# A change to a kernel

A Trainium2 kernel in raw Bass. Each change is traced through the code before it is run; then its result is given, and at the end why.

## The inputs

The reference program's inputs, by name, type and shape:

~~~text
x: float32 [12500, 128]
src: int32 [412500]
dst: int32 [412500]
edge_attr_64: float32 [412500, 64]
edge_weight: float32 [412500]
L0_gnn_W_msg_w: float32 [128, 192]
L0_gnn_W_msg_b: float32 [128]
L0_gnn_W_msg2_w: float32 [128, 128]
L0_gnn_W_msg2_b: float32 [128]
L0_gnn_W_apply_w: float32 [128, 256]
L0_gnn_W_apply_b: float32 [128]
L1_gnn_W_self: float32 [128, 128]
L1_gnn_b_self: float32 [128]
L1_gnn_W_nb: float32 [128, 128]
L1_gnn_b_nb: float32 [128]
L1_gnn_gamma: float32 [128]
L1_gnn_beta: float32 [128]
~~~

## The kernel

This version passes the check below.

~~~python
import concourse.bass as bass
from concourse import mybir
from contextlib import ExitStack
F32 = mybir.dt.float32
BF16 = mybir.dt.bfloat16
I32 = mybir.dt.int32
ALU = mybir.AluOpType
ACT = mybir.ActivationFunctionType
AX = mybir.AxisListType
ds = bass.ds
P = 128
N = 12500
E = 412500
DE = 64
G = 4
TILES_SB = 32
T = -(-E // (P * TILES_SB)) * TILES_SB
EP = T * P
NG = T // G
NBODY = NG // 8
NPOOL = T // TILES_SB
NTF, NREST = divmod(N, P)
NBATCH = -(-(N + P) // (P * G))
NT = NBATCH * G
NP = NT * P
LEN = EP // P
BIG = 3.4028234e38
LN_EPS = 1e-5
NORM_EPS = 1e-9
FILLS = -(-T // 512)
WS = ["wn", "wa1", "w2", "wa2", "wself", "wnb"]
BS = ["b_msg", "b2", "b_apply", "b_self", "b_nb", "gamma", "beta"]
def gnn(nc, x, edge_t, src_ring, dst_halo, dst_tiles, tile_base, weight_flat, mats, we, rows, out):
    p_table = nc.dram_tensor("p_table", (NP, P), F32, kind="Internal").ap()
    h_table = nc.dram_tensor("h_table", (NP, P), F32, kind="Internal").ap()
    ht_rows = nc.dram_tensor("ht_rows", (NBATCH * P, G * P), F32, kind="Internal").ap()
    self_rows = nc.dram_tensor("self_rows", (NP, P), F32, kind="Internal").ap()
    coef_flat = [nc.dram_tensor(n, (EP,), F32, kind="Internal").ap() for n in ("inv_flat", "alpha_flat")]
    with ExitStack() as ctx:
        def sb(name, shape, dt=F32):
            return ctx.enter_context(nc.sbuf_tensor(name, shape, dt))
        def sem(name):
            return ctx.enter_context(nc.semaphore(name))
        acc = sb("acc", [P, NP])
        xq = sb("xq", [P, NT, P])
        work = sb("work", [P, (10 * G + T // P + 1) * P])
        dloc = sb("dloc", [P, T])
        coef = sb("coef", [P, T])
        base = sb("base", [1, T], I32)
        rows_ring = sb("rows_ring", [P, 8 * G, P])
        idx = sb("idx", [P, 2, 4 * G], I32)
        onehot = sb("onehot", [P, 2, G * P])
        wmat = sb("wmat", [P, len(WS), P])
        we_sb = sb("we_sb", [P, P])
        brow = sb("brow", [P, len(BS), P])
        ident = sb("ident", [P, P])
        iota = sb("iota", [P, P])
        ones_b = sb("ones_b", [P, P], BF16)
        bias3 = sb("bias3", [P, 4, P], BF16)
        onec = sb("onec", [P, 1])
        zeroc = sb("zeroc", [P, 1])
        eps = sb("eps", [P, 1])
        stat6 = sb("stat6", [P, NT, 6])
        mean = sb("mean", [P, NT])
        var = sb("var", [P, NT])
        sc_a = sb("sc_a", [P, NT])
        sc_b = sb("sc_b", [P, NT])
        keep = sb("keep", [P, 4])
        rowk = sb("rowk", [1, 4 * P])
        w = {n: wmat[:, i, :] for i, n in enumerate(WS)}
        b = {n: brow[:, i, :] for i, n in enumerate(BS)}
        bias_at = {n: i for i, n in enumerate(("b_msg", "b2", "b_apply", "b_sn"))}
        def bias_rows(n):
            return bias3[:, bias_at[n]:bias_at[n] + 1, :].to_broadcast([P, G, P])
        def over4(n):
            return brow[:, BS.index(n):BS.index(n) + 1, :].to_broadcast([P, G, P])
        def four(ap):
            return ap.rearrange("p (t f) -> p t f", f=P)
        def flat(ap):
            return ap.rearrange("p t f -> p (t f)")
        def tiles(ap):
            return [ap[:, t * P:(t + 1) * P] for t in range(G)]
        def batch(c):
            return ds(c * (G * P), G * P)
        def q_rows(c):
            return xq[:, ds(c * G, G), :]
        def q_tile(c, t):
            return flat(xq[:, ds(c * G + t, 1), :])
        def u_tile(c, t):
            return acc[:, ds(c * (G * P) + t * P, P)]
        def of_tile(arr, c, t):
            return arr[:, ds(c * G + t, 1)]
        def scan_arrays(room):
            halo = room[:, 0:LEN + 2].bitcast(I32)
            eq = room[:, 3 * LEN + 2:3 * LEN + 2 + (LEN + 2) // 2].bitcast(BF16)[:, 0:LEN + 1]
            return halo, room[:, 0:LEN], room[:, LEN + 2:2 * LEN + 2], room[:, 2 * LEN + 2:3 * LEN + 2], eq
        cnt_arrays = scan_arrays(acc)
        soft_arrays = scan_arrays(flat(xq[:, :, :]))
        place = [work[:, 512 * n:512 * n + 512] for n in range(10)]
        stage = four(work[:, 10 * 512:])
        wgt = work[:, 10 * 512:10 * 512 + LEN]
        ef_ring, z_sb, m1t_sb, m2_sb = work[:, 0:2048], place[4:6], place[6:8], place[8:10]
        ring4 = [rows_ring[:, 4 * n:4 * n + 4, :] for n in range(6)]
        normed0, ht0, p_out = ring4[0:2], [flat(r) for r in ring4[2:4]], [flat(r) for r in ring4[4:6]]
        rest, split = flat(rows_ring[:, 24:28, :]), flat(rows_ring[:, 28:30, :]).bitcast(BF16)
        ht_in, sums_in, normed1, h2_out = place[0:2] + place[4:6], place[2:4], place[4:6], place[6:10]
        h2_in, h2t, self_out = place[8:10], place[0:2], place[4:6]
        squares, self_in, fin = place[6:8] + place[2:4], place[4:6] + place[8:10], place[0:2]
        banks = [ctx.enter_context(nc.psum_tensor(f"bank{i}", [P, G * P], F32)) for i in range(8)]
        ps_z, ps_m1t, ps_m2, ps_agg = banks[0:2], banks[2:4], banks[4:6], banks[6:8]
        ps_nb = banks[2:6]
        names = """weights_loaded counts_in_loaded soft_in_loaded tile_arrays_loaded pad_zeroed constants_made
            vector_order pool_order pool_turns vector_turns
            bias_ready var0_ready root0_ready normed0_ready normed0_turned ht0_ready p_in_psum p_ready
            ends_ready ends_turned ends_read carry_ready carry_turned carry_read
            less_max_ready exp_ready scalars_ready scalars_stored
            scalars_staged scalars_turned coef_filled sums_zeroed0 ring_zeroed dloc_ready x_reloaded
            counts_made z_in_psum z_ready m1t_in_psum m1t_ready m2_in_psum m2_ready onehot0_ready sums0_in_psum sums0_added
            x1_sums_copied x1_in_psum x1_added var1_ready root1_ready normed1_ready h2_ready sums_zeroed1
            h2_turned h2t_ready self_in_psum self_ready
            onehot1_ready sums1_in_psum sums1_added
            squares_ready norms_in_psum norm_root_ready nb_sums_copied nb_in_psum u_ready
            unit_arg_ready unit_root_ready var2_ready root2_ready centred_ready scaled_ready fin_ready""".split()
        S = {n: sem(n) for n in names}
        pair_names = "ht_stored p_stored h2_loaded self_stored out_stored edges_loaded idx0_loaded idx1_loaded"
        S2 = {n: [sem(f"{n}_{h}") for h in range(2)] for n in pair_names.split()}
        S2 |= {n: [sem(f"{n}_{h}") for h in range(4)] for n in ("ht_loaded", "h2_stored", "self_loaded")}
        s_x = [sem(f"x_loaded_{n}") for n in range(4)]
        s_rows = [[sem(f"rows{layer}_gathered_{k}") for k in range(8)] for layer in range(2)]
        s_idx = [S2["idx0_loaded"], S2["idx1_loaded"]]
        block = ctx.enter_context(nc.Block())
        def later(c, lag=1):
            return not isinstance(c, int) or c >= lag
        def each(eng, count, body):
            body(0)
            with eng.Fori(1, count) as c:
                body(c)
        def rounds(eng, body, slots, lag=0):
            for c in range(slots):
                body(c, c, 0)
            with eng.Fori(1, NBATCH // slots) as i:
                for h in range(slots):
                    body(slots * i + h, h, i)
            for c in range(NBATCH // slots * slots, NBATCH + lag):
                body(c, c % slots, c // slots)
        def pairs(eng, body, lag=0):
            rounds(eng, body, 2, lag)
        def used(slots, h):
            return (NBATCH - 1 - h) // slots + 1
        def has(c, lag=0):
            return not isinstance(c, int) or 0 <= c - lag < NBATCH
        def before(c, h, i):
            return c - 1, 1 - h, (i if h else i - 1)
        def bodies(eng, body, between=()):
            between = dict(between)
            body(0)
            at = 1
            for stop in [*sorted(between), NBODY]:
                if stop > at:
                    with eng.Fori(at, stop) as i:
                        body(i)
                at = stop
                if stop in between:
                    between[stop]()
            body(NBODY)
        def live(i, k, lag):
            return not isinstance(i, int) or 0 <= 8 * i + k - lag < NG
        class Order:
            def __init__(self, eng, s):
                self.eng, self.s, self.start, self.n = eng, s, 0, 0
            def link(self, ins):
                self.n += 1
                ins.then_inc(self.s, 1)
                self.eng.wait_ge(self.s, self.start + self.n)
            def rounds(self, body, slots):
                start = self.start + self.n
                def counted(c, h, i):
                    self.start, self.n = start + c, 0
                    body(c, h, i)
                    assert self.n == 1
                rounds(self.eng, counted, slots)
                self.start, self.n = start + NBATCH, 0
        STRIDE = 8
        at_step = [1 + STRIDE * (n + 1) for n in range(11)]
        parts = [0, 24, 48, 72, NTF]
        @block.sync
        def _(sp):
            def tiled(table, t0, t1):
                return table[t0 * P:t1 * P, :].rearrange("(t p) f -> p t f", p=P)
            def table_rows(table, c):
                return table[ds(c * (G * P), G * P), :].rearrange("(t p) f -> p t f", p=P)
            sp.dma_start(cnt_arrays[0], dst_halo).then_inc(S["counts_in_loaded"], 16)
            sp.dma_start(xq[:, 0:parts[1], :], tiled(x, 0, parts[1])).then_inc(s_x[0], 16)
            sp.dma_start(brow[:, :, :].rearrange("p k f -> p (k f)"), rows.partition_broadcast(P)).then_inc(S["weights_loaded"], 16)
            for n in range(1, 4):
                sp.dma_start(xq[:, parts[n]:parts[n + 1], :], tiled(x, parts[n], parts[n + 1])).then_inc(s_x[n], 16)
            sp.wait_ge(S["pad_zeroed"], 2)
            sp.dma_start(xq[0:NREST, NTF, :], x[NTF * P:N, :]).then_inc(s_x[3], 16)
            sp.dma_start(wmat[:, :, :], mats.rearrange("k p f -> p k f")).then_inc(S["weights_loaded"], 16)
            sp.dma_start(we_sb[0:DE, :], we).then_inc(S["weights_loaded"], 16)
            sp.dma_start(dloc[:, :].bitcast(I32), dst_tiles).then_inc(S["tile_arrays_loaded"], 16)
            sp.dma_start(coef[:, :].bitcast(I32), tile_base.partition_broadcast(P)).then_inc(S["tile_arrays_loaded"], 16)
            sp.dma_start(base[0:1, :], tile_base.rearrange("(a t) -> a t", a=1)).then_inc(S["tile_arrays_loaded"], 16)
            def store_p(c, h, i):
                if has(c):
                    sp.wait_ge(S["ht0_ready"], c + 1)
                    sp.dma_start(ht_rows[ds(c * P, P), :], ht0[h]).then_inc(S2["ht_stored"][h], 16)
                if has(c, 1):
                    c, h, i = before(c, h, i)
                    sp.wait_ge(S["p_ready"], c + 1)
                    sp.dma_start(table_rows(p_table, c), four(p_out[h])).then_inc(S2["p_stored"][h], 16)
            pairs(sp, store_p, lag=1)
            def store_scalars(n):
                sp.wait_ge(S["scalars_ready"], n + 1)
                tot = (cnt_arrays, soft_arrays)[n][3]
                sp.dma_start(coef_flat[n].rearrange("(p l) -> p l", p=P), tot).then_inc(S["scalars_stored"], 16)
            def stage_scalars(n):
                whole = T // P
                sp.wait_ge(S["scalars_stored"], 16 * n + 16)
                sp.dma_start(stage[:, 0:whole, :], coef_flat[n][0:whole * P * P].rearrange("(b t e) -> t b e", t=P, e=P)).then_inc(S["scalars_staged"], 16)
                sp.dma_start(stage[0:T - whole * P, whole, :], coef_flat[n][whole * P * P:EP].rearrange("(t e) -> t e", e=P)).then_inc(S["scalars_staged"], 16)
            def load_idx(layer, half, h, free):
                if free is not None:
                    sp.wait_ge(free, 4 * half - 4)
                sp.dma_start(idx[:, h, :], src_ring[ds(half, 1), :, :].rearrange("a p t -> (a p) t")).then_inc(s_idx[layer][h], 16)
            def loads0(i):
                for h in range(2):
                    half = 2 * i + h
                    if later(i):
                        load_idx(0, half, h, S["z_ready"])
                    for c in range(2):
                        chunk = 2 * half + c
                        if later(chunk, 2):
                            sp.wait_ge(S["z_in_psum"], 2 * chunk - 2)
                        sp.dma_start(ef_ring[0:DE, c * 1024:(c + 1) * 1024],
                                     edge_t[ds(chunk, 1), :, :].rearrange("a p t -> (a p) t")).then_inc(S2["edges_loaded"][c], 16)
            def load_soft():
                sp.wait_ge(S["coef_filled"], FILLS)
                sp.dma_start(soft_arrays[0], dst_halo).then_inc(S["soft_in_loaded"], 16)
                sp.dma_start(wgt, weight_flat.rearrange("(p l) -> p l", p=P)).then_inc(S["soft_in_loaded"], 16)
            def reload_x():
                sp.wait_ge(S["pad_zeroed"], 3)
                for n in range(4):
                    sp.dma_start(xq[:, parts[n]:parts[n + 1], :], tiled(x, parts[n], parts[n + 1])).then_inc(S["x_reloaded"], 16)
                sp.dma_start(xq[0:NREST, NTF, :], x[NTF * P:N, :]).then_inc(S["x_reloaded"], 16)
            for h in range(2):
                load_idx(0, h, h, None)
            store_scalars(0)
            stage_scalars(0)
            sp.wait_ge(S["ring_zeroed"], 1)
            loads0(0)
            at = 1
            for stop, what in ((2, load_soft), (at_step[-1] + 1, lambda: store_scalars(1)), (at_step[-1] + 5, reload_x), (NPOOL, None)):
                with sp.Fori(at, stop) as i:
                    loads0(i)
                at = stop
                if what:
                    what()
            def load_ht(c, h, i):
                if later(c, 4):
                    sp.wait_ge(S["x1_in_psum"], c - 3)
                elif h < 2:
                    sp.wait_ge(S["z_in_psum"], NG)
                else:
                    sp.wait_ge(S["m1t_in_psum"], NG)
                sp.dma_start(ht_in[h], ht_rows[ds(c * P, P), :]).then_inc(S2["ht_loaded"][h], 16)
            rounds(sp, load_ht, 4)
            sp.wait_ge(S["sums0_added"], T)
            stage_scalars(1)
            for h in range(2):
                load_idx(1, h, h, None)
            def store_h2(c, h, i):
                sp.wait_ge(S["h2_ready"], c + 1)
                sp.dma_start(table_rows(h_table, c), four(h2_out[h])).then_inc(S2["h2_stored"][h], 16)
            rounds(sp, store_h2, 4)
            for h in range(4):
                sp.wait_ge(S2["h2_stored"][h], 16 * used(4, h))
            def beside1(c, h, i):
                if has(c):
                    if later(c, 2):
                        sp.wait_ge(S["h2_turned"], c - 1)
                    sp.dma_start(four(h2_in[h]), table_rows(h_table, c)).then_inc(S2["h2_loaded"][h], 16)
                if has(c, 2):
                    sp.wait_ge(S["self_ready"], c - 1)
                    sp.dma_start(table_rows(self_rows, c - 2), four(self_out[h])).then_inc(S2["self_stored"][h], 16)
                if later(c):
                    for half in range(2):
                        load_idx(1, 2 * c + half, half, S["sums1_in_psum"])
            pairs(sp, beside1, lag=2)
            with sp.Fori(NBATCH + 2, NPOOL) as i:
                for h in range(2):
                    load_idx(1, 2 * i + h, h, S["sums1_in_psum"])
            for h in range(2):
                sp.wait_ge(S2["self_stored"][h], 16 * used(2, h))
            def load_self(c, h, i):
                if later(c, 4):
                    sp.wait_ge(S["u_ready"], c - 3)
                sp.dma_start(four(self_in[h]), table_rows(self_rows, c)).then_inc(S2["self_loaded"][h], 16)
            rounds(sp, load_self, 4)
            def store_out(c, h, i):
                sp.wait_ge(S["fin_ready"], c + 1)
                if isinstance(c, int) and (c + 1) * G > NTF:
                    for t in range(c * G, NTF):
                        sp.dma_start(out[t * P:(t + 1) * P, :], four(fin[h])[:, t - c * G, :]).then_inc(S2["out_stored"][h], 16)
                    sp.dma_start(out[NTF * P:N, :], four(fin[h])[0:NREST, NTF - c * G, :]).then_inc(S2["out_stored"][h], 16)
                else:
                    sp.dma_start(table_rows(out, c), four(fin[h])).then_inc(S2["out_stored"][h], 16)
            pairs(sp, store_out)
            extra = NTF - NTF // G * G
            for h in range(2):
                sp.wait_ge(S2["out_stored"][h], 16 * (used(2, h) + (extra if (NBATCH - 1) % 2 == h else 0)))
        @block.gpsimd
        def _(pool):
            pool.memset(xq[:, NTF:NT, :], 0.0).then_inc(S["pad_zeroed"], 1)
            pool.memset(we_sb[:, :], 0.0).then_inc(S["pad_zeroed"], 1)
            pool.memset(ident[:, :], 0.0).then_inc(S["pool_order"], 1)
            pool.iota(iota[:, :], [[1, P]], base=0, channel_multiplier=0,
                      allow_small_or_imprecise_dtypes=True).then_inc(S["constants_made"], 1)
            pool.memset(ones_b[:, :], 1.0).then_inc(S["constants_made"], 1)
            pool.memset(onec[:, :], 1.0).then_inc(S["constants_made"], 1)
            pool.memset(eps[:, :], LN_EPS).then_inc(S["constants_made"], 1)
            pool.memset(zeroc[:, :], 0.0).then_inc(S["constants_made"], 1)
            pool.wait_ge(S["pool_order"], 1)
            pool.affine_select(out=ident[:, :], in_=ident[:, :], compare_op=ALU.not_equal, fill=1.0,
                               base=0, pattern=[[-1, P]], channel_multiplier=1).then_inc(S["constants_made"], 1)
            pool.memset(ef_ring, 0.0).then_inc(S["ring_zeroed"], 1)
            def gather(layer, table, i):
                for h in range(2):
                    pool.wait_ge(s_idx[layer][h], 16 * i + 16)
                    pool.sem_inc(S["pool_turns"], 1)
                    for k in range(4):
                        for j in range(G):
                            pool.indirect_dma_start(
                                out=rows_ring[:, 16 * h + G * k + j, :], out_offset=None, in_=table[:, :],
                                in_offset=bass.IndirectOffsetOnAxis(ap=idx[:, h, G * k + j:G * k + j + 1], axis=0),
                            ).then_inc(s_rows[layer][4 * h + k], 16)
            pool.wait_ge(S["bias_ready"], 1)
            for h in range(2):
                pool.wait_ge(S2["p_stored"][h], 16 * used(2, h))
                pool.wait_ge(S2["ht_stored"][h], 16 * used(2, h))
            each(pool, NPOOL, lambda i: gather(0, p_table, i))
            with pool.Fori(0, NBATCH) as c:
                pool.wait_ge(S["x1_sums_copied"], c + 1)
                pool.sem_inc(S["pool_turns"], 1)
                pool.tensor_copy(acc[:, batch(c)], zeroc[:, :].to_broadcast([P, G * P])).then_inc(S["sums_zeroed1"], 1)
            for h in range(4):
                pool.wait_ge(S2["h2_stored"][h], 16 * used(4, h))
            each(pool, NPOOL, lambda i: gather(1, h_table, i))
            with pool.Fori(0, NBATCH) as c:
                pool.wait_ge(S["centred_ready"], c + 1)
                pool.sem_inc(S["pool_turns"], 1)
                u4 = four(acc[:, batch(c)])
                pool.tensor_tensor(u4, u4, over4("gamma"), ALU.mult).then_inc(S["scaled_ready"], 1)
        @block.scalar
        def _(act):
            act.wait_ge(S["constants_made"], 6)
            act.wait_ge(S["var0_ready"], 1)
            act.activation(sc_a[:, :], var[:, :], ACT.Sqrt, bias=eps[:, :]).then_inc(S["root0_ready"], 1)
            def table_p(c, h, i):
                if has(c):
                    act.wait_ge(S["normed0_turned"], c + 1)
                    if later(c, 2):
                        act.wait_ge(S["p_in_psum"], c - 1)
                        act.wait_ge(S2["ht_stored"][h], 16 * i)
                    act.activation(ht0[h], ps_z[h][:, :], ACT.Relu).then_inc(S["ht0_ready"], 1)
                if has(c, 1):
                    c, h, i = before(c, h, i)
                    act.wait_ge(S["p_in_psum"], c + 1)
                    if later(c, 2):
                        act.wait_ge(S2["p_stored"][h], 16 * i)
                    act.activation(p_out[h], ps_m1t[h][:, :], ACT.Copy).then_inc(S["p_ready"], 1)
            pairs(act, table_p, lag=1)
            def fill(n):
                for q in range(FILLS):
                    act.wait_ge(S["scalars_turned"], n * FILLS + q + 1)
                    width = min(512, T - 512 * q)
                    act.activation(coef[:, 512 * q:512 * q + width], ps_m1t[q % 2][:, 0:width], ACT.Copy).then_inc(S["coef_filled"], 1)
            act.wait_ge(S["counts_made"], 1)
            at0, at1 = 2 * LEN + 2, 3 * LEN + 2
            for a, b_ in ((0, at0), (at1, NP)):
                act.activation(acc[:, a:b_], zeroc[:, :].to_broadcast([P, b_ - a]), ACT.Copy).then_inc(S["sums_zeroed0"], 1)
            act.wait_ge(S["dloc_ready"], 1)
            act.wait_ge(S["scalars_stored"], 16)
            act.activation(acc[:, at0:at1], zeroc[:, :].to_broadcast([P, at1 - at0]), ACT.Copy).then_inc(S["sums_zeroed0"], 1)
            fill(0)
            def layer0(i):
                for k in range(8):
                    if live(i, k, 1):
                        g, slot = 8 * i + k - 1, (k + 1) % 2
                        act.wait_ge(S["m1t_in_psum"], g + 1)
                        if later(g, 2):
                            act.wait_ge(S["m2_in_psum"], g - 1)
                        act.activation(m1t_sb[slot], ps_m1t[slot][:, :], ACT.Relu).then_inc(S["m1t_ready"], 1)
                    if live(i, k, 2):
                        g, slot = 8 * i + k - 2, k % 2
                        act.wait_ge(S["m2_in_psum"], g + 1)
                        if later(g, 2):
                            act.wait_ge(S["sums0_in_psum"], g - 1)
                        act.activation(m2_sb[slot], ps_m2[slot][:, :], ACT.Relu).then_inc(S["m2_ready"], 1)
            def exponentials():
                act.wait_ge(S["less_max_ready"], 1)
                act.activation(wgt, wgt, ACT.Exp).then_inc(S["exp_ready"], 1)
            bodies(act, layer0, {at_step[4]: exponentials})
            def copy_sums(copied, read):
                def body(c, h, i):
                    if later(c, 2):
                        act.wait_ge(read, c - 1)
                    act.activation(sums_in[h], acc[:, batch(c)], ACT.Copy).then_inc(copied, 1)
                pairs(act, body)
            act.wait_ge(S["z_in_psum"], NG)
            act.wait_ge(S["sums0_added"], T)
            copy_sums(S["x1_sums_copied"], S["x1_in_psum"])
            fill(1)
            act.wait_ge(S["var1_ready"], 1)
            act.activation(sc_a[:, :], var[:, :], ACT.Sqrt, bias=eps[:, :]).then_inc(S["root1_ready"], 1)
            def table_h2(c, h, i):
                act.wait_ge(S["normed1_ready"], c + 1)
                if later(c, 4):
                    act.wait_ge(S2["h2_stored"][h], 16 * i)
                act.activation(h2_out[h], normed1[h % 2], ACT.Relu).then_inc(S["h2_ready"], 1)
            rounds(act, table_h2, 4)
            def self_part(c, h, i):
                act.wait_ge(S["h2_turned"], c + 1)
                if later(c, 2):
                    act.wait_ge(S["self_in_psum"], c - 1)
                act.activation(h2t[h], ps_m1t[h][:, :], ACT.Copy).then_inc(S["h2t_ready"], 1)
                act.wait_ge(S["self_in_psum"], c + 1)
                if later(c, 2):
                    act.wait_ge(S2["self_stored"][h], 16 * i)
                act.activation(self_out[h], ps_m2[h][:, :], ACT.Copy).then_inc(S["self_ready"], 1)
            pairs(act, self_part)
            act.wait_ge(S["sums1_added"], T)
            def norms(c, h, i):
                if later(c, 4):
                    act.wait_ge(S["norms_in_psum"], c - 3)
                act.activation(squares[h], acc[:, batch(c)], ACT.Square).then_inc(S["squares_ready"], 1)
            rounds(act, norms, 4)
            act.wait_ge(S["norms_in_psum"], NBATCH)
            act.activation(sc_a[:, :], ps_z[0][:, 0:NT], ACT.Sqrt).then_inc(S["norm_root_ready"], 1)
            copy_sums(S["nb_sums_copied"], S["nb_in_psum"])
            act.wait_ge(S["unit_arg_ready"], 1)
            act.activation(sc_b[:, :], sc_b[:, :], ACT.Sqrt).then_inc(S["unit_root_ready"], 1)
            act.wait_ge(S["var2_ready"], 1)
            act.activation(sc_a[:, :], sc_a[:, :], ACT.Sqrt, bias=eps[:, :]).then_inc(S["root2_ready"], 1)
        @block.vector
        def _(dve):
            order = Order(dve, S["vector_order"])
            link = order.link
            def row_stats(src, c):
                dve.sem_inc(S["vector_turns"], 1)
                for t in range(G):
                    ins = dve.bn_stats(flat(stat6[:, ds(c * G + t, 1), :]), src(c, t))
                return ins
            def mean_and_var():
                me, se, mo, so = (stat6[:, :, n] for n in (1, 2, 4, 5))
                link(dve.tensor_tensor(mean[:, :], me, mo, ALU.subtract))
                link(dve.tensor_tensor(mean[:, :], mean[:, :], mean[:, :], ALU.mult))
                link(dve.scalar_tensor_tensor(var[:, :], mean[:, :], P / 4.0, se, ALU.mult, ALU.add))
                link(dve.tensor_tensor(var[:, :], var[:, :], so, ALU.add))
                link(dve.tensor_scalar(var[:, :], var[:, :], 1.0 / P, None, ALU.mult))
                link(dve.tensor_tensor(mean[:, :], me, mo, ALU.add))
                link(dve.tensor_scalar(mean[:, :], mean[:, :], 0.5, None, ALU.mult))
            def normalise(dst, src, c, scale):
                for t in range(G):
                    ins = dve.tensor_scalar(dst(t), src(c, t), of_tile(mean, c, t), of_tile(scale, c, t), ALU.subtract, ALU.mult)
                return ins
            link(dve.memset(rowk[:, :], 0.0))
            dve.wait_ge(S["constants_made"], 6)
            carries = [0]
            def scan(dst, mask, data, op0, op1, initial, back):
                way = slice(None, None, -1) if back else slice(None)
                link(dve.tensor_tensor_scan(dst[:, way], mask[:, way], data[:, way], initial, op0, op1))
            def carried_scan(dst, mask, data, op0, op1, initial, back):
                scan(dst, mask, data, op0, op1, initial, back)
                carries[0] += 1
                n = carries[0]
                end = dst[:, 0:1] if back else dst[:, LEN - 1:LEN]
                link(dve.tensor_copy(keep[:, 2:3], end))
                dve.sem_inc(S["ends_ready"], 1)
                dve.wait_ge(S["ends_turned"], n)
                link(dve.tensor_copy(rowk[0:1, 0:2 * P], ps_z[0][0:1, 0:2 * P]))
                dve.sem_inc(S["ends_read"], 1)
                ends, flags = rowk[0:1, 0:P], rowk[0:1, P:2 * P]
                if op0 == ALU.min:
                    link(dve.tensor_scalar(flags, flags, 2.0, -1.0, ALU.mult, ALU.add))
                    link(dve.tensor_scalar(flags, flags, BIG, None, ALU.mult))
                if back:
                    link(dve.tensor_tensor_scan(rowk[0:1, 3 * P:4 * P - 1][:, ::-1], flags[:, 1:P][:, ::-1], ends[:, 1:P][:, ::-1], initial, op0, op1))
                else:
                    link(dve.tensor_tensor_scan(rowk[0:1, 2 * P + 1:3 * P], flags[:, 0:P - 1], ends[:, 0:P - 1], initial, op0, op1))
                dve.sem_inc(S["carry_ready"], 1)
                dve.wait_ge(S["carry_turned"], n)
                link(dve.tensor_copy(keep[:, 3:4], ps_z[1][:, 0:1]))
                dve.sem_inc(S["carry_read"], 1)
                scan(dst, mask, data, op0, op1, keep[:, 3:4], back)
            def equalities(arrays):
                halo, _, _, _, eq = arrays
                link(dve.tensor_tensor(eq, halo[:, 1:LEN + 2], halo[:, 0:LEN + 1], ALU.is_equal))
            def forward(arrays, mask, data, op0, op1, initial):
                carried_scan(arrays[2], mask, data, op0, op1, initial, False)
            def back_over(arrays):
                _, _, fwd, tot, eq = arrays
                same_after = eq[:, 1:LEN + 1]
                link(dve.scalar_tensor_tensor(fwd, same_after, 0.0, fwd, ALU.is_equal, ALU.mult))
                carried_scan(tot, same_after, fwd, ALU.mult, ALU.add, 0.0, True)
            link(dve.memset(keep[:, :], 0.0))
            dve.wait_ge(S["counts_in_loaded"], 16)
            equalities(cnt_arrays)
            cnt_eq = cnt_arrays[4]
            link(dve.tensor_reduce(keep[:, 0:1], cnt_eq[:, 0:LEN], AX.X, ALU.min))
            link(dve.tensor_reduce(keep[:, 1:2], cnt_eq[:, 1:LEN + 1], AX.X, ALU.min))
            forward(cnt_arrays, cnt_eq[:, 0:LEN], onec[:, :].to_broadcast([P, LEN]), ALU.mult, ALU.add, 0.0)
            back_over(cnt_arrays)
            dve.sem_inc(S["counts_made"], 1)
            for n in range(4):
                dve.wait_ge(s_x[n], 16 if n < 3 else 32)
                with dve.Fori(parts[n] // (3 * G), parts[n + 1] // (3 * G)) as c:
                    for third in range(3):
                        row_stats(q_tile, 3 * c + third)
            row_stats(q_tile, NBATCH - 1)
            link(dve.memset(keep[:, 2:3], 0.0))
            mean_and_var()
            dve.sem_inc(S["var0_ready"], 1)
            dve.wait_ge(S["weights_loaded"], 48)
            link(dve.tensor_tensor(b["b_self"], b["b_self"], b["b_nb"], ALU.add))
            biases, bias_parts = flat(brow[:, 0:4, :]), flat(bias3[:, :, :])
            link(dve.tensor_copy(split, biases))
            link(dve.tensor_scalar(bias_parts, split, ident[:, 0:1], None, ALU.mult))
            link(dve.tensor_tensor(rest, biases, split, ALU.subtract))
            for part in (1, 2):
                link(dve.tensor_copy(split, rest))
                link(dve.scalar_tensor_tensor(bias_parts, split, ident[:, part:part + 1], bias_parts, ALU.mult, ALU.add))
                if part == 1:
                    link(dve.tensor_tensor(rest, rest, split, ALU.subtract))
            dve.sem_inc(S["bias_ready"], 1)
            dve.wait_ge(S["root0_ready"], 1)
            link(dve.reciprocal(sc_a[:, :], sc_a[:, :]))
            def norm0(c, h, i):
                if later(c, 2):
                    dve.wait_ge(S["normed0_turned"], c - 1)
                normalise(lambda t: normed0[h][:, t, :], q_tile, c, sc_a).then_inc(S["normed0_ready"], 1)
            pairs(dve, norm0)
            dve.reciprocal(cnt_arrays[3], cnt_arrays[3]).then_inc(S["scalars_ready"], 1)
            dve.wait_ge(S["tile_arrays_loaded"], 48)
            dve.tensor_tensor(dloc[:, :], dloc[:, :].bitcast(I32), coef[:, :].bitcast(I32), ALU.subtract).then_inc(S["dloc_ready"], 1)
            _, lim, fwd, tot, eq = soft_arrays
            same_before = eq[:, 0:LEN]
            def limits():
                dve.wait_ge(S["soft_in_loaded"], 32)
                equalities(soft_arrays)
                link(dve.tensor_scalar(lim, same_before, 2.0, -1.0, ALU.mult, ALU.add))
                link(dve.tensor_scalar(lim, lim, BIG, None, ALU.mult))
            def less_max():
                dve.tensor_tensor(wgt, wgt, tot, ALU.subtract).then_inc(S["less_max_ready"], 1)
            def forward_sums():
                dve.wait_ge(S["exp_ready"], 1)
                forward(soft_arrays, same_before, wgt, ALU.mult, ALU.add, 0.0)
            def invert(n):
                part = tot[:, n * LEN // 4:(n + 1) * LEN // 4]
                link(dve.reciprocal(part, part))
                if n == 3:
                    dve.tensor_tensor(tot, tot, wgt, ALU.mult).then_inc(S["scalars_ready"], 1)
            def clear_last_tiles():
                dve.wait_ge(S["scalars_stored"], 32)
                dve.memset(xq[:, NTF:NT, :], 0.0).then_inc(S["pad_zeroed"], 1)
            steps = [limits,
                     lambda: forward(soft_arrays, lim, wgt, ALU.min, ALU.max, -BIG),
                     lambda: back_over(soft_arrays),
                     less_max,
                     lambda: None,
                     forward_sums,
                     lambda: back_over(soft_arrays),
                     lambda: invert(0), lambda: invert(1), lambda: invert(2), lambda: invert(3)]
            def bases(group):
                _, at = nc.values_load_multi_w_load_instructions(
                    base[0:1, ds(G * group, G)], engines=[mybir.EngineType.DVE], min_val=0, max_val=N,
                    skip_runtime_bounds_check_because="destinations are nodes or N")
                return at
            def sums_and_onehots(i, k, lag_sum, lag_hot, in_psum, added, hot):
                adds, hots = live(i, k, lag_sum), live(i, k, lag_hot)
                gs, gh = 8 * i + k - lag_sum, 8 * i + k - lag_hot
                if adds:
                    at = bases(gs)
                    dve.wait_ge(in_psum, gs + 1)
                for j in range(G):
                    if adds:
                        if later(gs * G + j):
                            dve.wait_ge(added, gs * G + j)
                        win = acc[:, ds(at[j], P)]
                        dve.tensor_tensor(win, win, ps_agg[k % 2][:, j * P:(j + 1) * P], ALU.add).then_inc(added, 1)
                    if hots:
                        t = gh * G + j
                        ins = dve.tensor_scalar(onehot[:, k % 2, j * P:(j + 1) * P], iota[:, :], dloc[:, ds(t, 1)], coef[:, ds(t, 1)],
                                                ALU.is_equal, ALU.mult)
                if hots:
                    ins.then_inc(hot, 1)
            def layer0(i):
                for k in range(8):
                    g, slot = 8 * i + k, k % 2
                    if live(i, k, 0):
                        dve.wait_ge(S["z_in_psum"], g + 1)
                        dve.wait_ge(s_rows[0][k], 64 * i + 64)
                        if later(g, 2):
                            dve.wait_ge(S["m1t_in_psum"], g - 1)
                        dve.tensor_tensor(four(z_sb[slot]), four(ps_z[slot][:, :]),
                                          rows_ring[:, G * k:G * k + G, :], ALU.add).then_inc(S["z_ready"], 1)
                    sums_and_onehots(i, k, 4, 2, S["sums0_in_psum"], S["sums0_added"], S["onehot0_ready"])
            dve.wait_ge(S["coef_filled"], FILLS)
            dve.wait_ge(S["sums_zeroed0"], 3)
            bodies(dve, layer0, [*zip(at_step, steps), (at_step[-1] + 3, clear_last_tiles)])
            dve.wait_ge(S["x_reloaded"], 80)
            def x1(c, h, i):
                dve.wait_ge(S["x1_in_psum"], c + 1)
                ins = dve.tensor_tensor(q_rows(c), q_rows(c), four(ps_z[h][:, :]), ALU.add)
                link(ins)
                dve.sem_inc(S["x1_added"], 1)
                row_stats(q_tile, c)
            order.rounds(x1, 2)
            link(dve.memset(keep[:, 2:3], 0.0))
            mean_and_var()
            dve.sem_inc(S["var1_ready"], 1)
            dve.wait_ge(S["root1_ready"], 1)
            link(dve.reciprocal(sc_a[:, :], sc_a[:, :]))
            def norm1(c, h, i):
                if later(c, 2):
                    dve.wait_ge(S["h2_ready"], c - 1)
                normalise(lambda t: four(normed1[h])[:, t, :], q_tile, c, sc_a).then_inc(S["normed1_ready"], 1)
            pairs(dve, norm1)
            def layer1(i):
                for k in range(8):
                    sums_and_onehots(i, k, 2, 0, S["sums1_in_psum"], S["sums1_added"], S["onehot1_ready"])
            dve.wait_ge(S["coef_filled"], 2 * FILLS)
            dve.wait_ge(S["sums_zeroed1"], NBATCH)
            dve.sem_inc(S["vector_turns"], 1)
            def beside1(i):
                layer1(i)
                dve.tensor_tensor(q_rows(i), q_rows(i), over4("beta"), ALU.add)
            each(dve, NBATCH, beside1)
            with dve.Fori(NBATCH, NBODY) as i:
                layer1(i)
            layer1(NBODY)
            dve.wait_ge(S["norm_root_ready"], 1)
            link(dve.tensor_scalar(sc_a[:, :], sc_a[:, :], NORM_EPS, None, ALU.add))
            link(dve.reciprocal(sc_a[:, :], sc_a[:, :]))
            def u_rows(c, h, i):
                if has(c):
                    dve.wait_ge(S["nb_in_psum"], c + 1)
                    dve.wait_ge(S2["self_loaded"][h], 16 * i + 16)
                for t in range(G) if has(c) else ():
                    ins = dve.scalar_tensor_tensor(u_tile(c, t), ps_nb[h][:, t * P:(t + 1) * P], of_tile(sc_a, c, t),
                                                   four(self_in[h])[:, t, :], ALU.mult, ALU.add)
                if has(c):
                    ins.then_inc(S["u_ready"], 1)
                if has(c, 1):
                    dve.wait_ge(S["u_ready"], c)
                    row_stats(u_tile, c - 1)
            rounds(dve, u_rows, 4, lag=1)
            link(dve.memset(keep[:, 2:3], 0.0))
            mean_and_var()
            link(dve.tensor_tensor(sc_b[:, :], mean[:, :], mean[:, :], ALU.mult))
            link(dve.tensor_tensor(sc_b[:, :], sc_b[:, :], var[:, :], ALU.add))
            dve.tensor_scalar(sc_b[:, :], sc_b[:, :], P / 4.0, None, ALU.mult).then_inc(S["unit_arg_ready"], 1)
            dve.wait_ge(S["unit_root_ready"], 1)
            link(dve.tensor_scalar(sc_b[:, :], sc_b[:, :], NORM_EPS, None, ALU.add))
            link(dve.reciprocal(sc_b[:, :], sc_b[:, :]))
            link(dve.tensor_scalar(sc_b[:, :], sc_b[:, :], 0.5, None, ALU.mult))
            link(dve.tensor_tensor(sc_a[:, :], sc_b[:, :], sc_b[:, :], ALU.mult))
            dve.tensor_tensor(sc_a[:, :], sc_a[:, :], var[:, :], ALU.mult).then_inc(S["var2_ready"], 1)
            dve.wait_ge(S["root2_ready"], 1)
            link(dve.reciprocal(sc_a[:, :], sc_a[:, :]))
            link(dve.tensor_tensor(sc_a[:, :], sc_a[:, :], sc_b[:, :], ALU.mult))
            def last(c, h, i):
                if has(c):
                    normalise(lambda t: u_tile(c, t), u_tile, c, sc_a).then_inc(S["centred_ready"], 1)
                if has(c, 2):
                    dve.wait_ge(S["scaled_ready"], c - 1)
                    if later(c, 4):
                        dve.wait_ge(S2["out_stored"][h], 16 * (i - 1))
                    dve.tensor_tensor(four(fin[h]), four(acc[:, batch(c - 2)]), q_rows(c - 2), ALU.add).then_inc(S["fin_ready"], 1)
            last(0, 0, 0)
            last(1, 1, 0)
            last(2, 0, 1)
            last(3, 1, 1)
            with dve.Fori(2, NBATCH // 2) as i:
                for h in range(2):
                    last(2 * i + h, h, i)
            for c in range(NBATCH // 2 * 2, NBATCH + 2):
                last(c, c % 2, c // 2)
        @block.tensor
        def _(pe):
            def turn(dst, src):
                for d, s in zip(tiles(dst), src):
                    ins = pe.transpose(d, s, ident[:, :])
                return ins
            def products(dst, pairs_of, bias=None):
                if bias is not None:
                    pe.matmul(four(dst), ones_b[:, :], bias_rows(bias), start=True, stop=False)
                for t in range(G):
                    for n, (left, right) in enumerate(pairs_of):
                        ins = pe.matmul(tiles(dst)[t], left[t], right[t] if isinstance(right, list) else right,
                                        start=bias is None and n == 0,
                                        stop=n == len(pairs_of) - 1 and (bias is None or t == G - 1))
                return ins
            def carry(n, back, groups):
                if groups:
                    pe.wait_ge(S["z_ready"], groups)
                pe.wait_ge(S["ends_ready"], n)
                pe.matmul(ps_z[0][0:1, 0:P], keep[:, 2:3], ident[:, :], start=True, stop=True)
                pe.matmul(ps_z[0][0:1, P:2 * P], keep[:, back:back + 1], ident[:, :], start=True, stop=True).then_inc(S["ends_turned"], 1)
                pe.wait_ge(S["carry_ready"], n)
                at = (3 if back else 2) * P
                pe.matmul(ps_z[1][:, 0:1], rowk[0:1, at:at + P], onec[0:1, 0:1], start=True, stop=True).then_inc(S["carry_turned"], 1)
                pe.wait_ge(S["ends_read"], n)
                pe.wait_ge(S["carry_read"], n)
            pe.wait_ge(S["constants_made"], 6)
            carry(1, 0, 0)
            carry(2, 1, 0)
            pe.wait_ge(S["weights_loaded"], 48)
            pe.wait_ge(S["bias_ready"], 1)
            def table_p(c, h, i):
                if has(c):
                    pe.wait_ge(S["normed0_ready"], c + 1)
                    if later(c, 2):
                        pe.wait_ge(S["ht0_ready"], c - 1)
                    turn(ps_z[h][:, :], [normed0[h][:, t, :] for t in range(G)]).then_inc(S["normed0_turned"], 1)
                if has(c, 1):
                    c, h, i = before(c, h, i)
                    pe.wait_ge(S["ht0_ready"], c + 1)
                    if later(c, 2):
                        pe.wait_ge(S["p_ready"], c - 1)
                    products(ps_m1t[h][:, :], [(tiles(ht0[h]), w["wn"])], "b_msg").then_inc(S["p_in_psum"], 1)
            pairs(pe, table_p, lag=1)
            def fill(n):
                pe.wait_ge(S["scalars_staged"], 32 * n + 32)
                for q in range(FILLS):
                    if n * FILLS + q > 1:
                        pe.wait_ge(S["coef_filled"], n * FILLS + q - 1)
                    for j in range(4 * q, min(4 * q + 4, T // P + 1)):
                        h = min(P, T - j * P)
                        ins = pe.transpose(ps_m1t[q % 2][:, (j % 4) * P:(j % 4) * P + h], stage[0:h, j, :], ident[0:h, 0:h])
                    ins.then_inc(S["scalars_turned"], 1)
            fill(0)
            pe.wait_ge(S["coef_filled"], FILLS)
            def layer0(i):
                for k in range(8):
                    if live(i, k, 0):
                        g, slot, c = 8 * i + k, k % 2, k // 2 % 2
                        pe.wait_ge(S2["edges_loaded"][c], 32 * i + 16 * (k // 4) + 16)
                        if later(g, 2):
                            pe.wait_ge(S["z_ready"], g - 1)
                        at = c * 1024 + slot * 512
                        products(ps_z[slot][:, :], [(tiles(ef_ring[:, at:at + 512]), we_sb[:, :])]).then_inc(S["z_in_psum"], 1)
                    if live(i, k, 1):
                        g, slot = 8 * i + k - 1, (k + 1) % 2
                        pe.wait_ge(S["z_ready"], g + 1)
                        if later(g, 2):
                            pe.wait_ge(S["m1t_ready"], g - 1)
                        turn(ps_m1t[slot][:, :], tiles(z_sb[slot])).then_inc(S["m1t_in_psum"], 1)
                    if live(i, k, 2):
                        g, slot = 8 * i + k - 2, k % 2
                        pe.wait_ge(S["m1t_ready"], g + 1)
                        if later(g, 2):
                            pe.wait_ge(S["m2_ready"], g - 1)
                        products(ps_m2[slot][:, :], [(tiles(m1t_sb[slot]), w["w2"])], "b2").then_inc(S["m2_in_psum"], 1)
                    if live(i, k, 3):
                        g, slot = 8 * i + k - 3, (k + 1) % 2
                        pe.wait_ge(S["m2_ready"], g + 1)
                        pe.wait_ge(S["onehot0_ready"], g + 1)
                        if later(g, 2):
                            pe.wait_ge(S["sums0_added"], 4 * g - 4)
                        products(ps_agg[slot][:, :], [(tiles(m2_sb[slot]), tiles(onehot[:, slot, :]))]).then_inc(S["sums0_in_psum"], 1)
            between = {}
            for n, (step, back) in enumerate(((1, 0), (2, 1), (5, 0), (6, 1))):
                between[at_step[step]] = lambda n=n, back=back, step=step: carry(3 + n, back, 8 * at_step[step])
            bodies(pe, layer0, between)
            def x1(c, h, i):
                pe.wait_ge(S2["ht_loaded"][h], 16 * i + 16)
                pe.wait_ge(S["x1_sums_copied"], c + 1)
                if later(c, 2):
                    pe.wait_ge(S["x1_added"], c - 1)
                products(ps_z[h % 2][:, :], [(tiles(ht_in[h]), w["wa1"]), (tiles(sums_in[h % 2]), w["wa2"])], "b_apply").then_inc(S["x1_in_psum"], 1)
            rounds(pe, x1, 4)
            fill(1)
            pe.wait_ge(S["coef_filled"], 2 * FILLS)
            def layer1(i):
                for k in range(8):
                    if live(i, k, 0):
                        g, slot = 8 * i + k, k % 2
                        pe.wait_ge(s_rows[1][k], 64 * i + 64)
                        pe.wait_ge(S["onehot1_ready"], g + 1)
                        if later(g, 2):
                            pe.wait_ge(S["sums1_added"], 4 * g - 4)
                        products(ps_agg[slot][:, :], [([rows_ring[:, G * k + j, :] for j in range(G)], tiles(onehot[:, slot, :]))]).then_inc(S["sums1_in_psum"], 1)
            def beside1(c, h, i):
                pe.wait_ge(S2["h2_loaded"][h], 16 * i + 16)
                if later(c, 2):
                    pe.wait_ge(S["h2t_ready"], c - 1)
                turn(ps_m1t[h][:, :], tiles(h2_in[h])).then_inc(S["h2_turned"], 1)
                layer1(c)
                pe.wait_ge(S["h2t_ready"], c + 1)
                if later(c, 2):
                    pe.wait_ge(S["self_ready"], c - 1)
                products(ps_m2[h][:, :], [(tiles(h2t[h]), w["wself"])], "b_sn").then_inc(S["self_in_psum"], 1)
            pairs(pe, beside1)
            with pe.Fori(NBATCH, NBODY) as i:
                layer1(i)
            def norms(c, h, i):
                pe.wait_ge(S["squares_ready"], c + 1)
                for t in range(G):
                    ins = pe.matmul(ps_z[0][:, ds(c * G + t, 1)], squares[h][:, t * P:(t + 1) * P], onec[:, :], start=True, stop=True)
                ins.then_inc(S["norms_in_psum"], 1)
            rounds(pe, norms, 4)
            def neighbours(c, h, i):
                pe.wait_ge(S["nb_sums_copied"], c + 1)
                if later(c, 4):
                    pe.wait_ge(S["u_ready"], c - 3)
                products(ps_nb[h][:, :], [(tiles(sums_in[h % 2]), w["wnb"])]).then_inc(S["nb_in_psum"], 1)
            rounds(pe, neighbours, 4)
_ARGS = ["x", "edge_t", "src_ring", "dst_halo", "dst_tiles", "tile_base", "weight_flat", "mats", "we", "rows"]
def kernel(x, src, dst, edge_attr_64, edge_weight, L0_gnn_W_msg_w, L0_gnn_W_msg_b, L0_gnn_W_msg2_w, L0_gnn_W_msg2_b,
           L0_gnn_W_apply_w, L0_gnn_W_apply_b, L1_gnn_W_self, L1_gnn_b_self, L1_gnn_W_nb, L1_gnn_b_nb, L1_gnn_gamma,
           L1_gnn_beta):
    import numpy as np
    import concourse.bacc as bacc
    from concourse.bass_utils import run_bass_kernel_spmd as run
    c = np.ascontiguousarray
    pad = EP - E
    dst_pad = np.pad(np.asarray(dst), (0, pad), constant_values=N)
    src_pad = np.pad(np.asarray(src), (0, pad))
    ends = np.pad(dst_pad, 1, constant_values=-1)
    edges = np.pad(np.asarray(edge_attr_64), ((0, pad), (0, 0)))
    wm, wa = np.asarray(L0_gnn_W_msg_w), np.asarray(L0_gnn_W_apply_w)
    arrays = {
        "x": c(x),
        "edge_t": c(edges.reshape(EP // 1024, 1024, DE).transpose(0, 2, 1)),
        "src_ring": c(src_pad.reshape(T // 16, 16, P).transpose(0, 2, 1)),
        "dst_halo": np.stack([ends[p * LEN:p * LEN + LEN + 2] for p in range(P)]),
        "dst_tiles": c(dst_pad.reshape(T, P).T),
        "tile_base": c(dst_pad.reshape(T, P)[:, 0]),
        "weight_flat": np.pad(np.asarray(edge_weight), (0, pad)),
        "mats": np.stack([wm[:, :P].T, wa[:, :P].T, np.asarray(L0_gnn_W_msg2_w).T, wa[:, P:].T,
                          np.asarray(L1_gnn_W_self), np.asarray(L1_gnn_W_nb)]),
        "we": c(wm[:, P:].T),
        "rows": np.concatenate([np.asarray(v) for v in (L0_gnn_W_msg_b, L0_gnn_W_msg2_b, L0_gnn_W_apply_b, L1_gnn_b_self,
                                                        L1_gnn_b_nb, L1_gnn_gamma, L1_gnn_beta)]),
    }
    nc = bacc.Bacc("TRN2", target_bir_lowering=False, num_devices=1)
    ins = [nc.dram_tensor(f"in_{n}", arrays[n].shape, mybir.dt.from_np(arrays[n].dtype), kind="ExternalInput").ap() for n in _ARGS]
    out = nc.dram_tensor("rows_out", (N, P), F32, kind="ExternalOutput").ap()
    gnn(nc, *ins, out)
    r = run(nc, [{f"in_{n}": arrays[n] for n in _ARGS}], core_ids=[0])
    return r.results[0]["rows_out"]
~~~

## The check

Each version is built for the chip and then run in the instruction-level simulator with its race detector on. The run must end, and the outputs must be finite and agree with the reference within bounds. A version can fail by a data race, a semaphore race, a deadlock, NaN or inf, wrong values, a read of memory that it has not written, or a refusal by the build. The simulator fills memory that was never written with NaN and refuses most reads of bytes that still belong to an earlier tile.

## Change 1, to the kernel above

~~~diff
--- before.py
+++ after.py
@@ -431,12 +431,14 @@
             pairs(act, self_part)
             act.wait_ge(S["sums1_added"], T)
             def norms(c, h, i):
-                if later(c, 4):
-                    act.wait_ge(S["norms_in_psum"], c - 3)
-                act.activation(squares[h], acc[:, batch(c)], ACT.Square).then_inc(S["squares_ready"], 1)
-            rounds(act, norms, 4)
-            act.wait_ge(S["norms_in_psum"], NBATCH)
-            act.activation(sc_a[:, :], ps_z[0][:, 0:NT], ACT.Sqrt).then_inc(S["norm_root_ready"], 1)
+                if has(c):
+                    if later(c, 4):
+                        act.wait_ge(S["norms_in_psum"], c - 3)
+                    act.activation(squares[h], acc[:, batch(c)], ACT.Square).then_inc(S["squares_ready"], 1)
+                if has(c, 2):
+                    act.wait_ge(S["norms_in_psum"], c - 1)
+                    act.activation(sc_a[:, ds((c - 2) * G, G)], ps_nb[(h + 2) % 4][:, 0:G], ACT.Sqrt).then_inc(S["norm_root_ready"], 1)
+            rounds(act, norms, 4, lag=2)
             copy_sums(S["nb_sums_copied"], S["nb_in_psum"])
             act.wait_ge(S["unit_arg_ready"], 1)
             act.activation(sc_b[:, :], sc_b[:, :], ACT.Sqrt).then_inc(S["unit_root_ready"], 1)
@@ -639,7 +641,7 @@
             with dve.Fori(NBATCH, NBODY) as i:
                 layer1(i)
             layer1(NBODY)
-            dve.wait_ge(S["norm_root_ready"], 1)
+            dve.wait_ge(S["norm_root_ready"], NBATCH)
             link(dve.tensor_scalar(sc_a[:, :], sc_a[:, :], NORM_EPS, None, ALU.add))
             link(dve.reciprocal(sc_a[:, :], sc_a[:, :]))
             def u_rows(c, h, i):
@@ -806,8 +808,10 @@
                 layer1(i)
             def norms(c, h, i):
                 pe.wait_ge(S["squares_ready"], c + 1)
+                if later(c, 4):
+                    pe.wait_ge(S["norm_root_ready"], c - 3)
                 for t in range(G):
-                    ins = pe.matmul(ps_z[0][:, ds(c * G + t, 1)], squares[h][:, t * P:(t + 1) * P], onec[:, :], start=True, stop=True)
+                    ins = pe.matmul(ps_nb[h][:, t:t + 1], squares[h][:, t * P:(t + 1) * P], onec[:, :], start=True, stop=True)
                 ins.then_inc(S["norms_in_psum"], 1)
             rounds(pe, norms, 4)
             def neighbours(c, h, i):
~~~

### Trace

1. The diff, in order.
   - ACT `norms`: the Square is guarded by `has(c)`. A new Sqrt of batch c-2 reads `ps_nb[(h + 2) % 4][:, 0:G]`, writes four columns of `sc_a` and increments `norm_root_ready`.
   - ACT: `rounds(act, norms, 4, lag=2)` replaces the plain rounds. The final `norms_in_psum >= NBATCH` wait and the whole-array Sqrt are removed.
   - DVE: the wait on `norm_root_ready` goes from 1 to NBATCH.
   - PE `norms`: new wait `norm_root_ready >= c - 3` from c = 4, and the output moves from column c*G+t of `ps_z[0]` (bank 0) to column t of `ps_nb[h]` (banks 2 to 5).

2. Constants. T = 3232, NG = 808, NBODY = 101, NBATCH = ceil(12628/512) = 25, NT = 100. `rounds` with 4 slots and lag 2 gives c = 0..3 with h = c. The loop i = 1..5 follows with c = 4i+h, which is 4..23, and the tail is c = 24, 25, 26 with h = 0, 1, 2.

3. Does each Sqrt find its bank and columns? PE puts batch c in `ps_nb[c % 4]`, columns 0..3. ACT trip 2 (h = 2) takes `ps_nb[0]` for batch 0, and trip 4 (h = 0) takes `ps_nb[2]` for batch 2. Trip 9 (h = 1) takes `ps_nb[3]` for batch 7. Trip 26 (h = 2) takes `ps_nb[0]` for batch 24, and 24 % 4 = 0. Output columns start at (c-2)*4, so 0 for the first and 96 for the last, ending at 100 = NT. In the loop c is symbolic and at least 4, so the start is at least 8. The tail has `has(25)` and `has(26)` false, so no 26th Square is issued, while `has(25, 2)` and `has(26, 2)` hold. The result is 25 Squares and 25 Sqrts, covering every column of `sc_a` once.

4. Is a sum complete when ACT reads it? `act.wait_ge(S["norms_in_psum"], c - 1)` for batch c-2: PE increments once per batch, on the last of its four matmuls, so c-1 means batches 0..c-2 are in PSUM. Trip 2 waits for 1 and trip 26 waits for 25. TensorE matmuls complete in program order by the Trainium skill's TensorE page, so the fourth covers the other three.

5. Can PE overwrite a bank that ACT still reads? PE batch c reuses the bank of batch c-4 and waits for `norm_root_ready >= c - 3`, which is the Sqrts of 0..c-4. At c = 4 that is 1, batch 0. At c = 9 it is 6, batch 5. At c = 24 it is 21, batch 20. While ACT reads batch c-2, PE can at most write c-1, c or c+1, all on other banks of the four. No bank conflict remains.

6. Do the two new waits form a cycle? PE batch c needs the Square of c and the Sqrt of c-4. The Sqrt of c-4 stands in ACT trip c-2, before the Square of c. ACT trip c needs PE batch c-4 for its Square and PE batch c-2 for its Sqrt. Run by hand: ACT trips 0 and 1 issue Squares 0 and 1. Trip 2 issues Square 2, then waits for PE 0, which needs only Square 0. PE 4 needs Square 4 (ACT trip 4, after PE 0 and PE 1) and Sqrt 0 (trip 2). At the end, PE 24 needs Square 24 and count 21. Trip 24 issues that Square on `norms_in_psum >= 21`, and Sqrt 20 came in trip 22. Trip 26 waits for PE 24. ACT trip c waits only for earlier PE batches, and PE batch c only for ACT trip c or an earlier one, so the chain drains.

7. Who held banks 2 to 5 before? `self_part` and PE `beside1` used `ps_m1t` and `ps_m2`. PE's last reads-by-others are ACT's copies `h2t` and `self_out` for c = 23 and 24. PE `norms(0)` waits for `squares_ready >= 1`, incremented by an ACT instruction that follows all of `self_part`. The PSUM page says the ScalarE queue is strict FIFO, so the Square's completion comes after those copies. The h2t copy is also awaited by `h2t_ready >= c + 1`. DVE reads none of these banks before `u_rows`.

8. What about the handover to `neighbours`? It writes `ps_nb[h]` and for c < 4 waits only for `nb_sums_copied >= c + 1`. Bank 2 was last read by the Sqrt of batch 24, banks 3, 4 and 5 by those of 21, 22 and 23. All these Sqrts precede `copy_sums` on ACT's FIFO, and the first copy's increment is what releases `neighbours(0)`. Bank 2 is therefore closed by the copy that stands right behind its last reader.

9. The removed wait `norms_in_psum >= NBATCH` also protected `sums_in` (place[2], place[3]), which are `squares[2]` and `squares[3]`. Does `copy_sums` overwrite a square still being read? Trip 26 waits for `norms_in_psum >= 25` before its Sqrt, and `copy_sums` follows. The protection survives in the tail. Inside the loop, Square c reuses the slot of c-4 and waits for c-3, as before.

10. `sc_a`: earlier readers are DVE's `normalise` calls in `norm1`. They precede the layer-1 sums on DVE, and ACT waits for `sums1_added >= T` before `norms`. DVE's next use waits for `norm_root_ready >= 25`, after all slices. With the old value 1 the last columns would be open, but the diff raises it. The semaphore has one incrementing engine, so no wait can be met by a foreign increment.

11. Operands and values. Each matmul is a single start=True product into one column. The skill's PSUM page has such a write clear bits across the bank but not data, so columns 0..2 keep their sums when column 3 is started. ACT reads PSUM fp32 and writes SBUF fp32 `[P, 4]`, legal for ScalarE, and reads only the four columns just written. Square and Sqrt alternate; the ScalarE page says the back end places a table load before any activation that needs one, so only time could change.

12. Forecast. The riskiest new access is `neighbours(0)` writing bank 2, which the Sqrt of batch 24 reads. `pe.wait_ge(S["nb_sums_copied"], c + 1)` closes it, since that increment lies behind the Sqrt on ACT's FIFO. Inside the loop, `pe.wait_ge(S["norm_root_ready"], c - 3)` closes bank reuse. Counts, tails and columns agree, so the version is expected to pass.

Verdict before the run: it passes the check (chance of passing: 94 in 100).

### Result

The version passed the check.

## Why change 1 passed

A near version failed with a data race:

~~~text
PsumBankConflict: PSUM bank conflict (core 0): Activation READ(bank0) and the earlier PE WRITE(bank0) both use PSUM bank 0, partitions 0-31, and nothing orders them: the earlier instruction is PE instruction #17725 and engine Activation is only synchronized with PE instructions through #17717.
Prior Instruction I-17040 :  PE Matmult out=[dt.float32@bank0_set+11:[[512, 128], [1, 1]]] in=[dt.float32@onec_set:[[1, 128], [1, 1]], dt.float32@work_set+1408:[[8448, 128], [1, 128]]] start_tensor_calc=True stop_tensor_calc=True tile_size=(128, 128) tile_position=(0, 0)  update:S[norms_in_psum]++1
[cut]
~~~

From that version to this one:

~~~diff
--- before.py
+++ after.py
@@ -438,6 +438,5 @@
                 if has(c, 2):
                     act.wait_ge(S["norms_in_psum"], c - 1)
-                    at = (h + 2) % 4 * G
-                    act.activation(sc_a[:, ds((c - 2) * G, G)], ps_z[0][:, at:at + G], ACT.Sqrt).then_inc(S["norm_root_ready"], 1)
+                    act.activation(sc_a[:, ds((c - 2) * G, G)], ps_nb[(h + 2) % 4][:, 0:G], ACT.Sqrt).then_inc(S["norm_root_ready"], 1)
             rounds(act, norms, 4, lag=2)
             copy_sums(S["nb_sums_copied"], S["nb_in_psum"])
@@ -813,5 +812,5 @@
                     pe.wait_ge(S["norm_root_ready"], c - 3)
                 for t in range(G):
-                    ins = pe.matmul(ps_z[0][:, h * G + t:h * G + t + 1], squares[h][:, t * P:(t + 1) * P], onec[:, :], start=True, stop=True)
+                    ins = pe.matmul(ps_nb[h][:, t:t + 1], squares[h][:, t * P:(t + 1) * P], onec[:, :], start=True, stop=True)
                 ins.then_inc(S["norms_in_psum"], 1)
             rounds(pe, norms, 4)
~~~

The risky place is the Sqrt that ACT runs while PE still works on later batches. At trip c, ACT has issued Squares up to c and waits only for `act.wait_ge(S["norms_in_psum"], c - 1)`, so PE may be writing batches c-1 and c. The read of `ps_nb[(h + 2) % 4][:, 0:G]` and the write to `ps_nb[h][:, t:t + 1]` keep batch c-2 in a bank that neither uses.

The near version held every batch in `ps_z[0]`, the four slots in separate columns. Its message names bank 0, +11, and input work_set+1408. Column 11 is h = 2, t = 3, and 1408 is 1024 + 3·128 inside `squares[2]`, so this write belongs to the slot h = 2. ACT is synchronized only through #17717, eight instructions before #17725. That likely is the last matmul of batch 0, the batch that the Sqrt of trip 2 reads, against the last matmul of batch 2.

The deciding rule comes from the message and the Trainium skill's PSUM page: two engines on one bank and quadrant must be ordered, even at disjoint columns. Reuse of a bank is closed by `pe.wait_ge(S["norm_root_ready"], c - 3)`. The kernel before the change read bank 0 only after `norms_in_psum` reached NBATCH.

The trace in hindsight. The forecast was right. Step 5 decided it, separating the Sqrt's bank from the banks PE can be writing. One bound there is looser than the code: "PE can at most write c-1, c or c+1". While the Sqrt of batch c-2 is pending, Square c+1 stands behind it in ACT's FIFO, so PE reaches c at most. The conclusion does not change. The other counts hold: 25 Squares, 25 Sqrts, thresholds 1, 6 and 21, last column end 100. The pass settles for the simulator the doubts on deadlock in step 6, the handover to `neighbours` in step 8, and columns kept under repeated `start=True` in step 11; a chip was not run.

To carry over. When a read of PSUM is moved from after the last matmul into the pipeline, list which batches the producer can still be writing at that read, and check that none shares the bank and quadrant, since disjoint columns do not help.
